# A change to a kernel

A Trainium2 kernel in Tile for eight cores. Each change is traced through the code before it is run; then its result is given, and at the end why.

## The inputs

From the reference program:

~~~python
kernel_name = 'mk_adj_resnorm_d1_adj_r2_dffa20'
_drawn_inputs = setup_float32
def setup_float32(seed: int=0):
    np.random.seed(seed)
    _w = jnp.asarray
    def _rec_inputs():
        import jax
        import jax.numpy as jnp
        _gk = jax.random.key(0)
        x = -0.0002928 + 1 * jax.random.normal(jax.random.fold_in(_gk, 1), (8192, 128), jnp.float32)
        _w = (1.0 + jnp.arange(8192, dtype=jnp.float32)) ** (-0.5)
        _w = _w / _w.mean()
        _pij = jnp.clip(0.000976562 * _w[:, None] * _w[None, :], 0.0, 1.0)
        _a = jax.random.uniform(jax.random.fold_in(_gk, 2), (8192, 8192)) < _pij
        _a = jnp.logical_or(_a, jnp.eye(8192, dtype=bool))
        _af = _a.astype(jnp.float32)
        _af = _af * jax.random.uniform(jax.random.fold_in(_gk, 3), (8192, 8192), jnp.float32, 0.05, 6.10351e-05)
        adj = _af
        return (x, adj)
    x, adj = _rec_inputs()
    def _L0_gnn_setup():
        import jax, jax.numpy as jnp
        import numpy as np
        N_NODES = 8192
        D_FEAT = 128
        key = jax.random.key(0)
        k1, k2, k3, k4 = jax.random.split(key, 4)
        X = jax.random.normal(k1, (N_NODES, D_FEAT), dtype=jnp.float32)
        A_hat = jax.random.uniform(k2, (N_NODES, N_NODES), dtype=jnp.float32) / N_NODES
        w = jax.random.uniform(k3, (N_NODES,), dtype=jnp.float32)
        W_agg = jax.random.normal(k4, (D_FEAT, D_FEAT), dtype=jnp.float32) / np.sqrt(D_FEAT)
        return {'X': X, 'A_hat': A_hat, 'w': w, 'W_agg': W_agg}
    _L0_gnn_all = _L0_gnn_setup()
    _L0_gnn_in = {k: v for k, v in _L0_gnn_all.items() if k in ('w', 'W_agg')}
    del _L0_gnn_all
    return {'x': x, 'adj': adj, 'L0_gnn_w': _L0_gnn_in['w'], 'L0_gnn_W_agg': _L0_gnn_in['W_agg']}
def setup_float32(seed=0):
    import zlib
    import numpy as np
    out = dict(_drawn_inputs(seed))
    spreads = {}
    factors = {}
    for name, (base, spread) in spreads.items():
        noise = np.random.default_rng([zlib.crc32(name.encode()), seed]).standard_normal(out[name].shape)
        drawn = base * np.exp(spread * noise) if base else spread * noise
        out[name] = jnp.asarray(drawn.astype(out[name].dtype))
    for name, factor in factors.items():
        out[name] = (out[name] * factor).astype(out[name].dtype)
    return out
def setup_inputs():
    return {k: jnp.asarray(v).astype(jnp.bfloat16) for k, v in setup_float32(0).items()}
~~~

## The kernel

This version passes the check below.

~~~python
import concourse.bass as bass
import concourse.tile as tile
from concourse import mybir
from concourse.libnrt import (
    PhysicalAddress,
    get_dma_mask_from_physical,
    logical_to_physical_core_id,
)
FP32 = mybir.dt.float32
BF16 = mybir.dt.bfloat16
ALU = mybir.AluOpType
ACTF = mybir.ActivationFunctionType
ENG = mybir.EngineType
N_CORES = 8
N = 8192
D = 128
HALF = N // 2
PAIR_ROWS = 2048
EPS = 1e-5
class Chunk:
    def __init__(self, name, off, units, k):
        self.name, self.off, self.units, self.k = name, off, units, k
        self.n = sum(units)
        self.own, self.p = self.n // 2, self.n // 2 // k
        self.starts = range(off, off + self.n, 32)
    def by_owner(self, ps):
        return ps.rearrange("f (p h k) -> f h p k", h=2, k=self.k)
    def dest(self, lo, n):
        w = 2 * self.k * D
        return self.off * D + lo * w, [[w, n], [PAIR_ROWS * D, 4], [1, w]]
class Wide(Chunk):
    def __init__(self, name, s):
        super().__init__(name, 256 * s, (128,) * 4, 2)
        self.s = s
        self.starts = [
            1024 * h + self.off + 64 * v + 32 * g for v in range(4) for h in range(2) for g in range(2)
        ]
    def by_owner(self, ps):
        return ps.rearrange("f (h p k) -> f h p k", h=2, k=2)
    def dest(self, lo, n):
        w = 2 * D
        return self.off * D + lo * w, [[w, n], [1024 * D, N_CORES], [1, w]]
class Direct:
    def __init__(self, name, off, units):
        self.name, self.off, self.units = name, off, units
        self.n = sum(units)
        self.k, self.p = self.n // 32, 128
BIG = [Wide(f"a{i}", i) for i in range(3)]
SMALL = [Chunk("b", 768, (128, 64, 64), 1), Chunk("c", 1792, (64, 64, 64), 1)]
SHARED = BIG + SMALL
SUMMED = BIG + SMALL[:1]
DIRECT = Direct("d", 1984, (64,))
def input_shard_spec():
    return {"adj": (("core_a", "core_b"), None)}
def route(arm, rank):
    lead = arm.logical - arm.logical % N_CORES
    target = logical_to_physical_core_id(lead + rank, arm.node_id_4, trn_type="TRN2")
    mask = get_dma_mask_from_physical(arm.pa.phys, target)
    return PhysicalAddress.from_phys(target), mask
def arrivals(arm, ranks):
    lead = arm.logical - arm.logical % N_CORES
    total = 0
    for r in ranks:
        src = logical_to_physical_core_id(lead + r, arm.node_id_4, trn_type="TRN2")
        total += get_dma_mask_from_physical(src, arm.pa.phys).bit_count()
    return total
def kernel(tc: tile.TileContext, ins: dict, outs: list) -> None:
    nc = tc.nc
    with (
        tc.sbuf_pool(name="const", bufs=1) as cpool,
        tc.sbuf_pool(name="araw", bufs=20) as apool,
        tc.sbuf_pool(name="work", bufs=3) as work,
        tc.sbuf_pool(name="tp", bufs=3) as tpool,
        tc.psum_pool(name="pagg", bufs=3) as pagg,
        tc.psum_pool(name="pout", bufs=2) as pout,
        tc.psum_pool(name="psig", bufs=1) as psig,
    ):
        part = {
            c.name: cpool.tile([128, c.own], BF16, name=f"part_{c.name}") for c in SHARED
        }
        recv = {
            c.name: cpool.tile([c.p, N_CORES, c.k, D], BF16, name=f"recv_{c.name}") for c in SHARED
        }
        d = DIRECT
        recv[d.name] = cpool.tile([128, 2, 4, d.n], BF16, name=f"recv_{d.name}")
        nc.vector.memset(recv[d.name][:], 0.0)
        x_sb = cpool.tile([128, 2, 16, D], BF16, name="x_sb")
        shared = [x_sb[:]] + [t[:] for t in part.values()] + [t[:] for t in recv.values()]
        with (
            tc.collective(
                replica_groups=[list(range(N_CORES))],
                shared_outs=shared,
                sems=2 * len(SHARED) + 2,
            ) as cc,
            tc.manual_schedule(
                engines={ENG.DVE, ENG.PE, ENG.Activation, ENG.SP, ENG.Pool}
            ),
        ):
            Body(tc, cc, ins, outs[0], x_sb, part, recv, cpool, apool, work, tpool, pagg, pout, psig).run()
class Body:
    def __init__(self, tc, cc, ins, out, x_sb, part, recv, cpool, apool, work, tpool, pagg, pout, psig):
        self.tc, self.nc, self.cc = tc, tc.nc, cc
        self.ins, self.out, self.part, self.recv = ins, out, part, recv
        self.cpool, self.apool, self.work, self.tpool = cpool, apool, work, tpool
        self.pagg, self.pout, self.psig = pagg, pout, psig
        self.x_sb, self.x_sem = x_sb, cc.sems[-1]
        names = [c.name for c in SHARED]
        self.xsem = {n: cc.sems[i] for i, n in enumerate(names)}
        gathered = names + [DIRECT.name]
        self.gsem = {n: cc.sems[len(names) + i] for i, n in enumerate(gathered)}
        self.hooks = []
        self.y, self.yc, self.mv, self.rs, self.st = {}, {}, {}, {}, {}
    def setup(self):
        nc, cpool = self.nc, self.cpool
        x, w, wagg = self.ins["x"], self.ins["L0_gnn_w"], self.ins["L0_gnn_W_agg"]
        pid = nc.partition_id()
        h = pid & 1
        pair = nc.s_assert_within(pid >> 1, 0, 3)
        self.h, self.is0 = h, pid == 0
        w_row = cpool.tile([1, PAIR_ROWS], BF16, name="w_row")
        nc.gpsimd.dma_start(w_row[:], w[bass.ds(pair * PAIR_ROWS, PAIR_ROWS)].unsqueeze(0))
        base1 = pair * PAIR_ROWS + h
        nb = len(BIG)
        xo = {}
        w_sb = self.w_sb = cpool.tile([D, D], BF16, name="w_sb")
        d = DIRECT
        wo_d = cpool.tile([128, d.k], BF16, name="wo_d")
        with nc.allow_non_contiguous_dma(reason="per-row scalars"):
            nc.gpsimd.dma_start(
                wo_d[:], bass.AP(tensor=w, offset=d.off, ap=[[PAIR_ROWS, 4], [d.k, 32], [1, d.k]])
            )
        nc.gpsimd.dma_start(w_sb[:], wagg[:, :])
        b, c = SMALL
        for ch in SMALL:
            xo[ch.name] = cpool.tile([ch.p, 1, D], BF16, name=f"xo_{ch.name}")
        nc.gpsimd.dma_start(xo[b.name][:, 0], x[bass.ds(base1 + b.off, b.p, step=2), :])
        self.late = [(xo[c.name][:, 0], x[bass.ds(base1 + c.off, c.p, step=2), :])]
        t = xo[d.name] = cpool.tile([128, d.k, D], BF16, name="xo_d")
        rows = [[PAIR_ROWS * D, 4], [d.k * D, 32], [1, d.k * D]]
        self.late.append((t[:], bass.AP(tensor=x, offset=d.off * D, ap=rows)))
        eps_sb = self.eps_sb = cpool.tile([128, 1], FP32, name="eps_sb")
        nc.gpsimd.memset(eps_sb[:], EPS)
        ones = cpool.tile([1, 128], BF16, name="ones")
        nc.gpsimd.memset(ones[:], 1.0)
        self.send_x()
        spread = self.spread = cpool.tile([128, 520], BF16, name="spread")
        nc.gpsimd.memset(spread[:], 0.0)
        nc.gpsimd.affine_select(
            spread[:], spread[:], pattern=[[1, 520]], compare_op=ALU.not_equal, fill=1.0,
            base=-4, channel_multiplier=-4,
        )
        self.pair = pair
        cols = 2 * nb + len(SMALL)
        pw = self.psig.tile([128, cols + d.n], FP32, name="pw")
        wide = w_row[:].rearrange("o (h s p j) -> o h s p j", h=2, s=4, j=2)
        slices = [wide[:, bass.ds(h, 1), i, :, j] for i in range(nb) for j in range(2)]
        for ch in SMALL:
            t = w_row[:, ch.off : ch.off + 256].rearrange("o (p h) -> o p h", h=2)
            slices.append(t[:, :, bass.ds(h, 1)].rearrange("o p h -> o h p"))
        for i, lhsT in enumerate(slices):
            nc.tensor.matmul(
                pw[:, i : i + 1], lhsT=lhsT.rearrange("o h p -> o (h p)"), rhs=ones[:, :1],
                start=True, stop=True,
            )
        nc.tensor.matmul(
            pw[:, cols:], lhsT=ones[:], rhs=w_row[:, d.off : d.off + d.n], start=True, stop=True
        )
        self.sg, sn = {}, {}
        sg_a = cpool.tile([128, cols], FP32, name="sg_a")
        sn_a = cpool.tile([128, cols + d.k], FP32, name="sn_a")
        nc.scalar.activation(sg_a[:], pw[:, :cols], ACTF.Sigmoid)
        nc.scalar.activation(sn_a[:, :cols], pw[:, :cols], ACTF.Sigmoid, scale=-1.0)
        nc.scalar.activation(sn_a[:, cols:], wo_d[:], ACTF.Sigmoid, scale=-1.0)
        self.s_bc = cpool.tile([128, d.n], FP32, name="s_bc")
        nc.scalar.activation(self.s_bc[:], pw[:, cols:], ACTF.Sigmoid)
        nc.gpsimd.tensor_scalar(sn_a[:], sn_a[:], 1.0, None, ALU.add)
        at = 0
        for ch in SHARED:
            self.sg[ch.name] = sg_a[: ch.p, at : at + ch.k]
            sn[ch.name] = sn_a[: ch.p, at : at + ch.k]
            at += ch.k
        sn[d.name] = sn_a[:, cols:]
        warm = cpool.tile([128, 1], FP32, name="warm")
        nc.scalar.activation(warm[:], eps_sb[:], ACTF.Sqrt)
        self.x2, self.yo = {}, {}
        self.xo, self.sn = xo, sn
        self.zsum, self.xsum, self.squares, self.nm = {}, {}, {}, {}
        for c in SUMMED:
            for kind, store in (("zs", self.zsum), ("xs", self.xsum), ("sq", self.squares)):
                t = store[c.name] = cpool.tile([128, c.k], FP32, name=f"{kind}_{c.name}")
                nc.gpsimd.memset(t[:], 0.0)
        for c in SHARED:
            self.x2[c.name] = cpool.tile([c.p, c.k, D], FP32, name=f"x2_{c.name}")
            self.yo[c.name] = self.recv[c.name][:, 0]
        self.x2[d.name] = cpool.tile([128, d.k, D], FP32, name="x2_d")
        self.yo[d.name] = cpool.tile([128, d.k, D], BF16, name="yo_d")
        self.keep(b)
    def keep_wide(self, c):
        po = self.xo[c.name] = self.pout.tile([128, 2, D], FP32, name="po")
        for e in range(4):
            to = self.spread[:, 4 - e : 516 - e].rearrange("k (q m) -> k q m", q=4)
            at = 8 * (c.s % 2) + 2 * e
            self.nc.tensor.matmul(
                po[:], lhsT=to[:, bass.ds(self.pair, 1)].rearrange("k o m -> k (o m)"),
                rhs=self.x_sb[:, c.s // 2, at : at + 2], start=(e == 0), stop=(e == 3),
            )
        self.keep(c)
    def keep(self, c):
        for j in range(c.k):
            self.nc.scalar.activation(
                self.x2[c.name][:, j], self.xo[c.name][:, j], ACTF.Identity,
                scale=self.sn[c.name][:, j : j + 1],
                accum_out=self.xsum[c.name][:, j : j + 1] if c in SUMMED else None,
            )
    def x_part(self, arm, m):
        return self.x_sb[:, arm.logical >> 1 & 1, 8 * m : 8 * (m + 1)]
    def load_first(self):
        early = [self.raw(1024) for _ in range(4)]
        for arm in self.tc.SwitchCoreId([ENG.SP, ENG.Activation], n=512):
            h, i = arm.logical & 1, arm.logical >> 1 & 1
            for t, row in zip(early, BIG[0].starts):
                self.nc.sync.dma_start(t[:], self.group_src(row, 0, 1024, h))
            x_half = self.ins["x"].rearrange(
                "(q h i m r u) f -> h i m q r (u f)", q=4, h=2, i=2, m=2, r=32
            )
            for m in range(2):
                self.nc.scalar.dma_start(self.x_part(arm, m), x_half[h, i, m])
        return early
    def load_last(self, plan):
        todo = []
        for rows, pieces in plan:
            at = 0
            for ms in pieces:
                todo += [(self.raw(256 * ms), row, 256 * at, 256 * ms) for row in rows]
                at += ms
        for arm in self.tc.SwitchCoreId([ENG.SP], n=512):
            for t, row, lo, cols in todo:
                self.nc.sync.dma_start(t[:], self.group_src(row, lo, cols, arm.logical & 1))
        return [t for t, *_ in todo]
    def send_x(self):
        for arm in self.tc.SwitchCoreId([ENG.Pool], n=512):
            rank = arm.logical % N_CORES
            pa, mask = route(arm, rank ^ 2)
            for m in range(2):
                self.cc.remote_dma(
                    self.x_part(arm, m), self.x_part(arm, m), remote_sem=self.x_sem,
                    pid=pa.pnc, routing_id=pa.rid, dma_engine_mask=mask,
                )
            self.cc.wait_inc(
                self.x_sem, 2 * arrivals(arm, [rank ^ 2]),
                acquire=[self.x_sb[:, 1 - (rank >> 1 & 1)]],
            )
    def swap(self, arm, c, agp):
        rank = arm.logical % N_CORES
        pa, mask = route(arm, rank ^ 1)
        self.cc.remote_dma(
            self.part[c.name][:], agp[:, 1 - rank % 2],
            remote_sem=self.xsem[c.name],
            pid=pa.pnc, routing_id=pa.rid, dma_engine_mask=mask,
        )
        self.cc.wait_inc(
            self.xsem[c.name], arrivals(arm, [rank ^ 1]), acquire=[self.part[c.name][:]]
        )
    def gather(self, arm, c):
        rank = arm.logical % N_CORES
        dst, sem = self.recv[c.name], self.gsem[c.name]
        if rank == 0:
            self.cc.wait_inc(sem, arrivals(arm, range(1, N_CORES)), acquire=[dst[:]])
            return
        pa, mask = route(arm, 0)
        if c is DIRECT:
            slot, src = dst[:, rank % 2, rank // 2], dst[:, 0, 0]
        else:
            slot, src = dst[:, rank], dst[:, 0]
        self.cc.remote_dma(
            slot, src, remote_sem=sem,
            pid=pa.pnc, routing_id=pa.rid, dma_engine_mask=mask,
        )
    def exchange(self, swaps, gathers):
        for arm in self.tc.SwitchCoreId([ENG.Pool], n=512):
            for c, agp in swaps:
                self.swap(arm, c, agp)
            for c in gathers:
                self.gather(arm, c)
    def raw(self, cols):
        return self.apool.tile([128, cols], BF16, name="raw", tag=f"raw{cols}",
                               bufs=6 if cols == 1024 else 12)
    def load(self, src, cols, queue=None):
        raw = self.raw(cols)
        (queue or self.nc.sync).dma_start(raw[:], src)
        return raw
    def group_src(self, row, lo, cols, h=None):
        src = self.ins["adj"][row : row + 32, :].rearrange("c (q m) -> q c m", q=4)
        return src[:, :, bass.ds((self.h if h is None else h) * 1024 + lo, cols)]
    def transpose(self, dst, raw, ms):
        pairs = raw[:].bitcast(FP32).rearrange("p (m r b) -> p m b r", m=ms, r=32)
        flat = dst.rearrange("p t c e -> p (t c e)").bitcast(FP32)
        return self.nc.vector.transpose(flat.rearrange("p (m b c) -> p m b c", m=ms, b=4), pairs)
    def unit(self, ps, rows, pieces, ahead, hold=None):
        nc, g = self.nc, len(rows)
        at = 0
        for ms in pieces:
            nt, cols = 8 * ms, 256 * ms
            t_sb = self.tpool.tile([128, g, nt // 2, 32, 2], BF16, name="t_sb",
                                   tag=f"t{g}_{ms}", bufs=5 if g == 4 else 4)
            for i in range(g):
                if ahead:
                    raw = ahead.pop(0)
                else:
                    raw = self.load(self.group_src(rows[i], 256 * at, cols), cols)
                self.seen = self.transpose(t_sb[:, i], raw, ms)
                self.groups += ms / 4
                self.run_hooks()
            if hold is not None and at + ms == 4:
                hold.append(lambda at=at, nt=nt, t_sb=t_sb: self.products(ps, at, nt, t_sb))
            else:
                self.products(ps, at, nt, t_sb)
            at += ms
    def products(self, ps, at, nt, t_sb):
        for tt in range(nt):
            t = 8 * at + tt
            self.nc.tensor.matmul(
                ps, lhsT=self.x_sb[:, t // 16, t % 16],
                rhs=t_sb[:, :, tt // 2, :, tt % 2],
                start=(t == 0), stop=(t == 31),
            )
    def run_hooks(self):
        while self.hooks and self.hooks[0][0] <= self.groups:
            self.hooks.pop(0)[1]()
    def at(self, lag, fn):
        self.hooks.append((self.groups + lag, fn))
        self.hooks.sort(key=lambda e: e[0])
    def project(self, c, agp):
        po = self.pout.tile([128, 2, D], FP32, name="po")
        z = self.y[c.name] = self.work.tile([128, 2, D], FP32, name="z")
        self.weigh(c, agp, po, z, bass.ds(self.h, 1))
    def weigh(self, c, agp, po, z, own):
        nc, p = self.nc, c.p
        for j in range(c.k):
            mine = agp[:, own, :].rearrange("f o (p k) -> f (o k) p", k=c.k)[:, j]
            nc.tensor.matmul(po[:p, j], lhsT=mine, rhs=self.w_sb[:], start=True, stop=False)
            other = self.part[c.name][:].rearrange("f (p k) -> f k p", k=c.k)[:, j]
            nc.tensor.matmul(po[:p, j], lhsT=other, rhs=self.w_sb[:], start=False, stop=True)
        for j in range(c.k):
            nc.scalar.activation(
                z[:p, j], po[:p, j], ACTF.Relu, scale=self.sg[c.name][:, j : j + 1],
                accum_out=self.zsum[c.name][:, j : j + 1] if c in SUMMED else None,
            )
    def reserve(self, c):
        work, name, k = self.work, c.name, c.k
        self.y[name] = work.tile([128, k, D], FP32, name=f"y_{name}", bufs=1)
        self.yc[name] = work.tile([c.p, k, D], BF16, name=f"yc_{name}", bufs=1)
        self.st[name] = work.tile([128, k, 6], FP32, name=f"st_{name}", bufs=1)
        self.mv[name] = work.tile([128, k, 2], FP32, name=f"mv_{name}", bufs=1)
        self.rs[name] = work.tile([128, k], FP32, name=f"rs_{name}", bufs=1)
    def bn(self, c, j):
        self.nc.vector.bn_stats(self.st[c.name][: c.p, j], self.y[c.name][: c.p, j])
    def aggregate(self, c):
        nc, p = self.nc, c.p
        mv, rs = self.mv[c.name], self.rs[c.name]
        for j in range(c.k):
            nc.vector.bn_aggr(mv[:p, j], self.st[c.name][:p, j])
        nc.scalar.activation(rs[:p], mv[:p, :, 1], ACTF.Sqrt, bias=self.eps_sb[:p])
    def big_add(self, c):
        nc, k = self.nc, c.k
        z = self.y[c.name]
        nc.gpsimd.tensor_tensor(z[:, :k], z[:, :k], self.x2[c.name][:], ALU.add)
        nm = self.nm[c.name] = self.work.tile([128, k], FP32, name="nm", tag=f"nm{k}")
        nc.gpsimd.tensor_tensor(nm[:], self.zsum[c.name][:], self.xsum[c.name][:], ALU.add)
        nc.gpsimd.tensor_scalar(nm[:], nm[:], -1.0 / D, None, ALU.mult)
    def big_var(self, c):
        nc, k = self.nc, c.k
        junk = self.work.tile([128, 2, D], BF16, name="junk")
        ss = self.squares[c.name]
        for j in range(k):
            nc.scalar.activation(
                junk[:, j], self.y[c.name][:, j], ACTF.Square,
                bias=self.nm[c.name][:, j : j + 1], accum_out=ss[:, j : j + 1],
            )
        nc.scalar.activation(ss[:], ss[:], ACTF.Sqrt, bias=self.eps_sb[:], scale=1.0 / D)
    def big_inverse(self, c):
        self.nc.vector.reciprocal(self.squares[c.name][:], self.squares[c.name][:])
    def big_scale(self, c):
        for j in range(c.k):
            self.nc.gpsimd.tensor_scalar(
                self.yo[c.name][:, j], self.y[c.name][:, j], self.nm[c.name][:, j : j + 1],
                self.squares[c.name][:, j : j + 1], ALU.add, ALU.mult,
            )
    def big_out(self, c):
        self.big_inverse(c)
        self.big_scale(c)
        if c in BIG[:-1]:
            self.exchange([], [c])
    def add(self, c):
        z = self.y[c.name]
        self.nc.vector.scalar_tensor_tensor(
            z[: c.p, 0], self.xo[c.name][:, 0], self.sn[c.name], z[: c.p, 0], ALU.mult, ALU.add
        )
    def centre(self, c, j, engine):
        p = c.p
        engine.tensor_scalar(
            self.yc[c.name][:, j], self.y[c.name][:p, j], self.mv[c.name][:p, j, 0:1], None,
            ALU.subtract,
        )
    def invert(self, c):
        rs = self.rs[c.name]
        self.nc.vector.reciprocal(rs[: c.p], rs[: c.p])
    def scale(self, c):
        rs = self.rs[c.name]
        for j in range(c.k):
            self.nc.vector.tensor_scalar(
                self.yo[c.name][:, j], self.yc[c.name][:, j], rs[: c.p, j : j + 1], None, ALU.mult
            )
    def shared_chunk(self, c, lags=(), pieces=(), ahead=()):
        ahead = list(ahead)
        agp = self.work.tile([128, 2, c.own], BF16, name="agp", tag=f"agp{c.n}", bufs=2)
        done = 0
        for i, n in enumerate(c.units):
            ps = self.pagg.tile([128, 128], FP32, name="ps")
            self.unit(ps[:, :n], c.starts[done // 32 : (done + n) // 32], pieces[i] if pieces else (4,),
                      ahead)
            half = slice(done // 2, (done + n) // 2)
            self.nc.scalar.copy(
                agp[:, :, half].rearrange("f h (p k) -> f h p k", k=c.k), c.by_owner(ps[:, :n])
            )
            done += n
        if lags:
            self.exchange([(c, agp)], [])
        steps = (
            lambda: self.keep_wide(c), lambda: self.project(c, agp), lambda: self.big_add(c),
            lambda: self.big_var(c), lambda: self.big_out(c),
        )
        for lag, fn in zip(lags, steps):
            self.at(lag, fn)
        return agp
    def direct_chunk(self, d, pieces, ahead, hold):
        ps = self.pagg.tile([128, 128], FP32, name="ps")
        done = 0
        for n in d.units:
            self.unit(ps[:, done : done + n], range(d.off + done, d.off + done + n, 32), pieces, ahead, hold)
            done += n
        return ps
    def direct_evac(self, d, ps):
        self.nc.vector.tensor_tensor(
            self.recv[d.name][:, 0, 0], ps[:, : d.n], self.s_bc[:], ALU.mult
        )
    def direct_project(self, d):
        for b in range(d.k):
            for hh in range(2):
                lhsT = self.recv[d.name][:, hh].rearrange("f q (i k) -> f k (q i)", k=d.k)[:, b]
                self.nc.tensor.matmul(
                    self.po_d[b][:], lhsT=lhsT, rhs=self.w_sb[:], start=(hh == 0), stop=(hh == 1)
                )
    def direct_add(self, d, j):
        self.nc.vector.scalar_tensor_tensor(
            self.y[d.name][:, j], self.po_d[j][:], 0.0, self.x2[d.name][:, j], ALU.max, ALU.add
        )
    def store_shared(self, c, queue, lo=0, hi=None, **kw):
        hi = hi or c.p
        offset, ap = c.dest(lo, hi - lo)
        dst = bass.AP(tensor=self.out, offset=offset, ap=ap)
        src = self.recv[c.name][lo:hi].rearrange("p r k f -> p (r k f)").rearrange(
            "p (q w) -> p q w", q=ap[1][1]
        )
        return queue.dma_start(dst, src, **kw)
    def store_direct(self, d, queue):
        dst = bass.AP(
            tensor=self.out, offset=d.off * D,
            ap=[[PAIR_ROWS * D, 4], [d.k * D, 32], [1, d.k * D]],
        )
        queue.dma_start(dst, self.yo[d.name][:].rearrange("p k f -> p (k f)"))
    def run(self):
        self.groups = 0.0
        early = self.load_first()
        self.setup()
        nc = self.nc
        a0, a1, a2 = BIG
        b, c = SMALL
        d = DIRECT
        self.shared_chunk(a0, (8, 10, 11, 12, 14), ahead=early)
        self.shared_chunk(a1, (8, 10, 11, 12, 14))
        self.shared_chunk(a2, (5, 7, 8, 9, 12))
        self.store_shared(a0, nc.sync, 0, 64, cond=self.is0)
        agp_b = self.shared_chunk(b)
        self.exchange([(b, agp_b)], [])
        last = [
            self.load(self.group_src(row, 768, 256), 256, nc.gpsimd)
            for row in (d.off, d.off + 32)
        ]
        xc, xd = self.late
        self.at(4.6, lambda: self.project(b, agp_b))
        self.at(4.6, lambda: nc.scalar.dma_start(*xd))
        self.at(5.6, lambda: self.big_add(b))
        self.at(6.6, lambda: self.big_var(b))
        pieces_c, pieces_d = ((4,), (2, 2), (2, 2)), (2, 1, 1)
        plan = [(c.starts[2 * v : 2 * v + 2], pieces_c[v]) for v in range(3)]
        ahead_c = self.load_last(plan + [((d.off, d.off + 32), pieces_d[:-1])])
        ahead_d = ahead_c[-4:] + last
        agp_c = self.shared_chunk(c, pieces=pieces_c, ahead=ahead_c)
        seen, hold = [], []
        self.at(0.9, lambda: seen.append(self.seen))
        ps = self.direct_chunk(d, pieces_d, ahead_d, hold)
        self.store_shared(a0, nc.sync, 64, 96, cond=self.is0)
        nc.sync.dma_start(*xc)
        first = self.store_shared(a0, nc.sync, 96, cond=self.is0)
        self.tc.add_manual_dep(
            first.ins, seen[0].ins.name,
            mybir.DependencyInfo(mybir.DependencyClass.Sync, mybir.DependencyReason.DATA),
            reason="stores after the last swap",
        )
        self.store_shared(a1, nc.sync, cond=self.is0)
        po_c = self.pout.tile([128, 2, D], FP32, name="po")
        self.po_d = [
            self.pout.tile([128, D], FP32, name=f"po_d{j}", bufs=1) for j in range(d.k)
        ]
        self.reserve(c)
        self.reserve(d)
        engines = [ENG.Pool, ENG.PE, ENG.Activation, ENG.DVE, ENG.SP]
        for arm in self.tc.SwitchCoreId(engines, n=512):
            self.swap(arm, c, agp_c)
            hold[0]()
            self.big_inverse(b)
            self.direct_evac(d, ps)
            self.gather(arm, a2)
            self.gather(arm, d)
            self.big_scale(b)
            self.gather(arm, b)
            rank = arm.logical % N_CORES
            self.weigh(c, agp_c, po_c, self.y[c.name], slice(rank % 2, rank % 2 + 1))
            (self.end_others if rank else self.end_first)(arm)
    def end_others(self, arm):
        c = SMALL[-1]
        self.add(c)
        self.bn(c, 0)
        self.aggregate(c)
        self.centre(c, 0, self.nc.vector)
        self.invert(c)
        self.scale(c)
        self.gather(arm, c)
    def end_first(self, arm):
        a2, (b, c), d, sync = BIG[-1], SMALL, DIRECT, self.nc.sync
        self.keep(d)
        self.direct_project(d)
        self.add(c)
        self.bn(c, 0)
        self.direct_add(d, 0)
        self.aggregate(c)
        self.centre(c, 0, self.nc.gpsimd)
        self.direct_add(d, 1)
        self.bn(d, 0)
        self.bn(d, 1)
        self.invert(c)
        self.aggregate(d)
        self.centre(d, 1, self.nc.gpsimd)
        self.scale(c)
        self.centre(d, 0, self.nc.vector)
        self.invert(d)
        self.scale(d)
        self.gather(arm, c)
        for ch in (a2, b, c):
            self.store_shared(ch, sync)
        self.store_direct(d, sync)
~~~

## The check

Each version is built for the chip and then run in the instruction-level simulator with its race detector on. The run must end, and the outputs must be finite and agree with the reference within bounds. A version can fail by a data race, a semaphore race, a deadlock, NaN or inf, wrong values, a read of memory that it has not written, or a refusal by the build. The simulator fills memory that was never written with NaN and refuses most reads of bytes that still belong to an earlier tile. Tile gives a tile its slot at its first write; tiles of one tag take their slots in the order in which the code first writes them, while other ready work may be reordered; a deadlock over slots is found when the kernel is built.

## Change 1, to the kernel above

~~~diff
--- before.py
+++ after.py
@@ -225,18 +225,24 @@
             )
             for m in range(2):
                 self.nc.scalar.dma_start(self.x_part(arm, m), x_half[h, i, m])
-        return early
+        return [t[:] for t in early]
     def load_last(self, plan):
-        todo = []
+        todo, ahead = [], []
         for rows, pieces in plan:
             at = 0
             for ms in pieces:
-                todo += [(self.raw(256 * ms), row, 256 * at, 256 * ms) for row in rows]
+                cols = 256 * ms
+                t = self.apool.tile([128, 2, cols], BF16, name="raw2", tag=f"rawtwo{cols}", bufs=4)
+                todo.append((t, rows[0], 256 * at, cols))
+                ahead += [t[:, g] for g in range(2)]
                 at += ms
         for arm in self.tc.SwitchCoreId([ENG.SP], n=512):
             for t, row, lo, cols in todo:
-                self.nc.sync.dma_start(t[:], self.group_src(row, lo, cols, arm.logical & 1))
-        return [t for t, *_ in todo]
+                src = self.ins["adj"][row : row + 64, :].rearrange(
+                    "(g c) (q h m) -> q c g h m", g=2, q=4, h=2
+                )
+                self.nc.sync.dma_start(t[:], src[:, :, :, arm.logical & 1, lo : lo + cols])
+        return ahead
     def send_x(self):
         for arm in self.tc.SwitchCoreId([ENG.Pool], n=512):
             rank = arm.logical % N_CORES
@@ -288,12 +294,12 @@
     def load(self, src, cols, queue=None):
         raw = self.raw(cols)
         (queue or self.nc.sync).dma_start(raw[:], src)
-        return raw
+        return raw[:]
     def group_src(self, row, lo, cols, h=None):
         src = self.ins["adj"][row : row + 32, :].rearrange("c (q m) -> q c m", q=4)
         return src[:, :, bass.ds((self.h if h is None else h) * 1024 + lo, cols)]
     def transpose(self, dst, raw, ms):
-        pairs = raw[:].bitcast(FP32).rearrange("p (m r b) -> p m b r", m=ms, r=32)
+        pairs = raw.bitcast(FP32).rearrange("p (m r b) -> p m b r", m=ms, r=32)
         flat = dst.rearrange("p t c e -> p (t c e)").bitcast(FP32)
         return self.nc.vector.transpose(flat.rearrange("p (m b c) -> p m b c", m=ms, b=4), pairs)
     def unit(self, ps, rows, pieces, ahead, hold=None):
@@ -479,14 +485,10 @@
         d = DIRECT
         self.shared_chunk(a0, (8, 10, 11, 12, 14), ahead=early)
         self.shared_chunk(a1, (8, 10, 11, 12, 14))
-        self.shared_chunk(a2, (5, 7, 8, 9, 12))
+        self.shared_chunk(a2, (5, 7, 8, 9, 13))
         self.store_shared(a0, nc.sync, 0, 64, cond=self.is0)
         agp_b = self.shared_chunk(b)
         self.exchange([(b, agp_b)], [])
-        last = [
-            self.load(self.group_src(row, 768, 256), 256, nc.gpsimd)
-            for row in (d.off, d.off + 32)
-        ]
         xc, xd = self.late
         self.at(4.6, lambda: self.project(b, agp_b))
         self.at(4.6, lambda: nc.scalar.dma_start(*xd))
@@ -494,8 +496,8 @@
         self.at(6.6, lambda: self.big_var(b))
         pieces_c, pieces_d = ((4,), (2, 2), (2, 2)), (2, 1, 1)
         plan = [(c.starts[2 * v : 2 * v + 2], pieces_c[v]) for v in range(3)]
-        ahead_c = self.load_last(plan + [((d.off, d.off + 32), pieces_d[:-1])])
-        ahead_d = ahead_c[-4:] + last
+        ahead_c = self.load_last(plan + [((d.off, d.off + 32), pieces_d)])
+        ahead_d = ahead_c[-6:]
         agp_c = self.shared_chunk(c, pieces=pieces_c, ahead=ahead_c)
         seen, hold = [], []
         self.at(0.9, lambda: seen.append(self.seen))
~~~

### Trace

**1. The diff, hunk by hunk.**
- `load_first` returns `t[:]` views of the four `raw1024` tiles.
- `load_last` replaces one `[128, cols]` tile per 32-row group with one `[128, 2, cols]` tile per 64 rows, tag `rawtwo{cols}`, `bufs=4`. The source becomes a four-dimensional view of `adj`, and the DMA stays inside `SwitchCoreId([ENG.SP])`.
- `load` returns `raw[:]`, and `transpose` drops its own `[:]`.
- In `run`, the last a2 lag goes from 12 to 13. The two Pool-queue loads `last` go away. The plan for d takes all of `pieces_d`, and `ahead_d = ahead_c[-6:]`.

**2. Views instead of tiles.** Does any path still hand `transpose` a tile, or index a view wrongly? `unit` takes `raw` from three sources. `ahead.pop(0)` gives `t[:]` from `load_first` or `t[:, g]` from `load_last`, and `self.load` gives `raw[:]`. All are `[128, cols]`. `raw.bitcast(FP32)` on `t[:, g]` has a contiguous last dimension of cols bf16 values, thus cols/2 FP32 words. For ms=2, cols=512 gives 256 = 2·32·4, which fits `(m r b)`. The g=1 half starts 2·cols bytes into the row, a multiple of 4. All operands stay in SBUF on VectorE. The types agree.

**3. The new source addresses.** Does `src[:, :, :, arm.logical & 1, lo : lo + cols]` pick the same elements as before? The old view took column `q*2048 + h*1024 + lo`. The new one splits 8192 columns as `(q h m)` with q=4, h=2, m=1024, giving the same column. Rows are `row + 32*g + c`, so half g holds the group at `row + 32g`. For c, `c.starts` is 1792, 1824, …, 1952, and pairs `starts[0:2]`, `[2:4]`, `[4:6]` each differ by 32. For d, rows 1984 and 2016 end at 2048, the last row of the pair's shard. Destination partition is `q*32 + c`, and dimension 0 alone carries partitions. The largest lo is 768 with cols 256, ending at 1024. The addresses match.

**4. Order of `ahead`.** Plan: c has `(4,)`, `(2,2)`, `(2,2)`, and d has `(2,1,1)`. Tiles in order are c0 (1024), c1p0 (512), c1p1 (512), c2p0 (512), c2p1 (512), dp0 (512), dp1 (256), dp2 (256). That is 8 tiles and 16 views. `shared_chunk(c)` pops 2 + 4 + 4 = 10, in the order piece then group, which is the order in `load_last`. The last six are d's views, and `direct_chunk` pops 2 + 2 + 2. Every view is written before its reader under the right name.

**5. The removed Pool loads.** Did anything wait on `last`? Its tiles were used only through `ahead_d`. The columns 768..1023 of d now come from dp2, at lo = 256·3. No semaphore of the collective goes with them. This closes.

**6. The a2 lag.** Hooks count from the end of a2. b adds 4+2+2 = 8 groups, so b's hooks stand at 12.6, 13.6 and 14.6 on that scale. `big_out(a2)` moves from 12 to 13, now after `project(b)` at 12.6 and before `big_add(b)` at 13.6. c and d add 6 + 2 groups, so 13 is reached inside c. `big_out(a2)` reads `y`, `nm` and `squares` under a2's own names, written at 8 and 9. `z` and `nm` have three slots, and b's new `z` is the fourth after a0, a1 and a2, so it takes a0's slot, whose readers were emitted earlier. `gather(arm, a2)` still comes in the final block, after `big_scale(a2)`. No reader is overtaken.

**7. Slots of the new tags.** Do the tiles written in one block fit their `bufs`? By tag:
- `rawtwo1024`: 1 tile against 4 slots.
- `rawtwo256`: 2 tiles against 4.
- `rawtwo512`: c1p0, c1p1, c2p0, c2p1, dp0, thus 5 tiles against `bufs=4`.

The former code put 4·2 + 2 = 10 tiles on `raw512` with 12 slots, so no tile there had to wait for another of the same block. Now dp0 must take the slot of c1p0.

**8. What frees c1p0's slot.** Its accesses are the DMA writes in the arms of `SwitchCoreId([ENG.SP])`, and two transposes reading `t[:, 0]` and `t[:, 1]`. The transposes are issued by `self.shared_chunk(c, pieces=pieces_c, ahead=ahead_c)`, which comes after `load_last` returns. A slot is released only after all accessors of its tile.

Could this be harmless, as a mere runtime wait of SP on VectorE? In straight-line code SP would issue c1p0, c1p1, c2p0, c2p1, VectorE would transpose c1p0, and dp0 would follow. But the loop `for t, row, lo, cols in todo` is the body of every arm. In the first arm, dp0's first write needs c1p0's slot, while the later arms still have to write c1p0 itself: `self.nc.sync.dma_start(t[:], ...)` with the same `t`. Those writes are accessors of c1p0 that stand behind the dp0 write in code order. So dp0 waits for a release that waits for writes behind it.

The second half of the cycle is independent of the arms' order. A switched block is scheduled as one unit, with outside instructions not interleaved. The transposes of c1p0 need the block's DMA, and the block cannot finish without dp0's slot, which needs the transposes.

**9. Can reordering escape?** SP is in `manual_schedule(engines={...})`, and tiles of one tag get their first writes in code order, so dp0 cannot come before c1p0 or take a different slot: all four are held by c tiles whose reads are all after the block. No earlier tile uses `rawtwo512`, and `load_last` runs once. The cycle stands on every schedule.

**10. Space, briefly.** `raw512` and `raw256` lose their users, freeing 12 + 6 KiB per partition. `rawtwo` adds 16 + 8 + 4 KiB. Net growth is 10 KiB; the total also depends on pools with many tags, and the new tags are modest beside 208 KiB. No sign of an overflow arises here.

**11. Weighing.** Addresses, view order, lags and the removed loads hold up. The one fault is five `rawtwo512` tiles first written in one switched block against four slots, whose release lies beyond that block. It should be met first, as a slot deadlock when the kernel is built, before any value is computed.

Verdict before the run: it deadlocks (chance of passing: 6 in 100).

### Result

The version deadlocked.

~~~text
concourse.bass_interp.DeadlockException: Deadlock detected!
Tile raw2_10724 (needed by I-10733, InstDMACopy from kernel.py::244) is waiting for a slot of tag 'rawtwo512' of pool 'araw' (bufs=4); all of that tag's slots are held by raw2_10720, raw2_10721, raw2_10722, raw2_10723.
If the tiles on a line above must be live at the same time, raise bufs= for their tag or give some of them another tag.
Core 0, ins I-10734, InstDMACopy from kernel.py::244 deadlocked waiting for instruction I-10733, InstDMACopy from kernel.py::244 to start in instruction I-10734
Core 0, ins I-10735, InstDMACopy from kernel.py::244 deadlocked waiting for instruction I-10734, InstDMACopy from kernel.py::244 to start in instruction I-10735
Core 0 deadlocked waiting for tile slot raw2_10724 (space=SB, bytes=262144, tag=Some("rawtwo512_araw_98")) in instruction I-10733
~~~

## Trying a fix

Steps 7 and 8 found this: raw2_10724 is dp0, the fifth `rawtwo512` tile; raw2_10720 to raw2_10723 are the four c pieces holding `bufs=4`. I-10733, the DMA on line 244, waits for a slot whose transposes come after the switched block. A repair can supply five 512-column slots.

~~~diff
--- before.py
+++ after.py
@@ -233,5 +233,6 @@
             for ms in pieces:
                 cols = 256 * ms
-                t = self.apool.tile([128, 2, cols], BF16, name="raw2", tag=f"rawtwo{cols}", bufs=4)
+                t = self.apool.tile([128, 2, cols], BF16, name="raw2", tag=f"rawtwo{cols}",
+                                    bufs={1024: 1, 512: 5, 256: 2}[cols])
                 todo.append((t, rows[0], 256 * at, cols))
                 ahead += [t[:, g] for g in range(2)]
~~~

The block first writes one 1024-column, five 512-column and two 256-column tiles, and `load_last` runs once, so each tile has its own slot. Space is 4 + 10 + 2 = 16 KiB per partition, against 12 + 6 = 18 KiB freed with `raw512` and `raw256`. The remaining risk is a fault the deadlock hid, in the four-dimensional source or the later `big_out` of a2; the recount of addresses and hooks shows none. Chance of passing: 90 in 100.

The patched version was refused by the build.

~~~text
ValueError: Unable to balance aps with more than 3 dims for APs raw2_10719 and adj with shapes [128, 2, 1, 1024] and [4, 32, 2, 1024]; aps [[2048, 128], [1024, 2], [1, 1], [1, 1024]] and [[2048, 4], [8192, 32], [262144, 2], [1, 1024]]
Generated at kernel.py:245
ant_traceback:   File "test.py", line 546, in test_kernel
_ret = kernel(tc, ins, outs)
File "kernel.py", line 99, in kernel
Body(tc, cc, ins, outs[0], x_sb, part, recv, cpool, apool, work, tpool, pagg, pout, psig).run()
File "kernel.py", line 500, in run
ahead_c = self.load_last(plan + [((d.off, d.off + 32), pieces_d)])
File "kernel.py", line 245, in load_last
self.nc.sync.dma_start(t[:], src[:, :, :, arm.logical & 1, lo : lo + cols])
[cut]
~~~

### A second try, on top of the first

The slot fault is gone, and one that it hid shows: the first patch fell short of this. The message sets raw2_10719, [128, 2, 1, 1024], against an `adj` view [4, 32, 2, 1024]. The change's `"(g c) (q h m) -> q c g h m"` gives strides 2048, 8192, 262144 and 1. No two adjacent source dimensions merge, and the tile's 128 partitions must split as 4 by 32, so four dimensions are left where the build balances three. The trace checked the addresses in step 3, never this count. The 512- and 256-column pieces have the same form. A repair must give each DMA three dimensions. Fixing g does it: `t[:, g]` from `group_src(row + 32 * g, ...)`, shape [4, 32, cols], the former loads' source form. Fixing q instead would need four DMAs per tile.

~~~diff
--- before.py
+++ after.py
@@ -240,8 +240,8 @@
         for arm in self.tc.SwitchCoreId([ENG.SP], n=512):
             for t, row, lo, cols in todo:
-                src = self.ins["adj"][row : row + 64, :].rearrange(
-                    "(g c) (q h m) -> q c g h m", g=2, q=4, h=2
-                )
-                self.nc.sync.dma_start(t[:], src[:, :, :, arm.logical & 1, lo : lo + cols])
+                for g in range(2):
+                    self.nc.sync.dma_start(
+                        t[:, g], self.group_src(row + 32 * g, lo, cols, arm.logical & 1)
+                    )
         return ahead
     def send_x(self):
~~~

The source is the three-dimensional view that the kernel's other `adj` loads already use, and the destination differs only in a row pitch of 2·cols elements. The paired tiles, the eight separate slots and the removal of the Pool loads stay. Each arm now issues 16 loads instead of 8. Both halves of a tile are written before their transposes. What could still fail is a further fault hidden behind this refusal, such as in the later a2 hook, but its slots and order recount cleanly. Chance of passing: 92 in 100.

The patched version passed the check.

The pass confirms both cures together: enough slots, and loads of three dimensions; the patched version was not run on a chip. The patch cures both faults and adds no wait of its own, but gives up the single load per 64 rows; paired tiles, removed Pool loads and lag 13 stay. The first patch changed the slot counts alone: its message reports no deadlock, but the build refused the source form, so that version never ran. Its recount of addresses and hooks could not find this, because it did not count dimensions.

## Why change 1 failed

The run met a slot deadlock: five `rawtwo512` tiles are first written in one switched block against `bufs=4`. A second fault lay hidden behind it, so two rules matter here. The first is that a slot is freed only after all accessors of its tile, and a switched block cannot wait for readers that themselves need the block's own loads; the latter follows from Tile's rule that a conditional block is scheduled as one unit, applied here to the switch. Twelve slots for ten tiles protected the old loads. The second rule comes from the build's refusal of the first repair: a DMA may keep at most three dimensions after balancing. `group_src` protected the old loads there, with one 32-row group each.

On a chip. The build stops while the instructions are being ordered, so no program exists and nothing reaches a chip.

The trace in hindsight. The forecast was right about the deadlock. Step 7 decided it, and step 8's argument from the transposes behind the block, with step 9, closed the cycle.

Step 11's "The one fault" is false. Step 1 names the four-dimensional view, but step 3 tests only its addresses and never counts the dimensions that a DMA can balance; the first repair met that refusal.

Step 3 has a further slip: "2016 end at 2048, the last row" should be 2047, since the slice ends before 2048.

Step 8's first argument, that later arms' writes hold c1p0's slot, is not shown by any run; the transposes suffice. Its atomic switch extends what is printed for conditional blocks.

The patched version ran with the same columns and rows, the same order of views and lag 13, and passed. The merged source of the failing version was never executed.

To carry over. When tiles of a preload are merged under a new tag, count per tag every tile first written inside one switched block and compare that with `bufs`, if their readers come only after the block. When their DMAs are merged too, count the dimensions left after source and destination are split to match, not only the addresses.
